# A change to a kernel

A Trainium2 kernel in raw Bass. Each change is traced through the code before it is run; then its result is given, and at the end why.

## The inputs

From the reference program:

~~~python
kernel_name = 'mk_xattn_ffn_d1_seqx_r8_db92a5'
~~~

The reference program's inputs, by name, type and shape:

~~~text
x: float32 [8, 128, 512]
ctx_4096: float32 [8, 128, 512]
L0_xattn_Wq: float32 [512, 4096]
L0_xattn_Wk: float32 [512, 512]
L0_xattn_Wv: float32 [512, 512]
L0_xattn_Wo: float32 [4096, 512]
L0_ffn_weight: float32 [512, 512]
L0_ffn_bias: float32 [512]
L0_ffn_gate_w: float32 [8, 512]
L0_ffn_in_channel_scale: float32 [8, 512]
L0_ffn_out_channel_scale: float32 [8, 512]
~~~

## The kernel

This version passes the check below. Parts that the changes do not touch are left out, as marked.

~~~python
import concourse.bass as bass
from concourse import mybir
from contextlib import ExitStack
HI, LO = 0, 1
TERMS = ((HI, HI), (HI, LO), (LO, HI))
def xattn_ffn(nc, x, ctx, wq, wk, wv, wo, ffn_w, ffn_b, gate_w, in_cs, out_cs, out):
    fp32 = mybir.dt.float32
    f32r = mybir.dt.float32r
    ALU = mybir.AluOpType
    ACT = mybir.ActivationFunctionType
    AX = mybir.AxisListType
    P = 128
    B, T, D = x.shape
    HC = D // P
    HEADS = wq.shape[1] // P
    G = wk.shape[1] // P
    QH = 4
    QUADS = HEADS // G // QH
    KEYS = 2 * T
    KC = KEYS // P
    E = gate_w.shape[0]
    HALF = 4
    NHALF = B // HALF
    UNITS = NHALF * QH
    PRE_UNITS = 2 * B + 2 * G * NHALF
    SCALE = float(P) ** -0.5
    EPS = 1e-5
    OS = 4
    LEAD = 4
    NB = KEYS // 32
    QB = P // 32
    es = ExitStack()
    with es:
        def sb(stack, name, shape, dt=fp32):
            return stack.enter_context(nc.sbuf_tensor(name, shape, dt))
        def sem(name):
            return es.enter_context(nc.semaphore(name))
        k_park = nc.dram_tensor("k_park", (G, P, B, 2, KEYS), fp32).ap()
        v_park = nc.dram_tensor("v_park", (G, P, B, 2, KC, P), fp32).ap()
        p_park = nc.dram_tensor("p_park", (4, P, NB * QH * 32), fp32).ap()
        xT = sb(es, "xT", [P, 2, HC, B * T], f32r)
        acc = sb(es, "acc", [P, B, D])
# ... lines 43 to 90 left out
        z_buf = raw_b[:, 0:2]
        z_pair = wq_pair[:, LO].rearrange("p (n s) (c t) -> p n s c t", n=2, c=HC)
        bank = [es.enter_context(nc.psum_tensor(f"bank{i}", [P, 512], fp32)) for i in range(8)]
        s_bank, t_bank, proj_bank = bank[0:2], bank[2:4], bank[6:8]
        av_bank, wo_bank = bank[4], bank[5]
        router_bank = t_bank * (B // 2)
        oscale_bank = [proj_bank[0]] * (B - 1) + [av_bank]
        prod_bank = [proj_bank[1]] * (B - 4) + [s_bank[0], s_bank[1], proj_bank[1], s_bank[0]]
        x_in = [sem(f"x_in{b}") for b in range(B)]
        c_in = [sem(f"c_in{b}") for b in range(B)]
        wv_in = [sem(f"wv_in{c}") for c in range(HC)]
# ... lines 102 to 113 left out
        stats_ready, mv_ready, rstd_ready, rstd_step, y_ready = (
            sem(n) for n in ("stats_ready", "mv_ready", "rstd_ready", "rstd_step", "y_ready"))
# ... lines 116 to 118 left out
        s_ready, max_ready, exp_ready, rsum_ready, prob_ready, turned, p_parked, p_in = (
            [sem(f"{n}{p}") for p in range(2)]
            for n in ("s_ready", "max_ready", "exp_ready", "rsum_ready", "prob_ready", "turned",
                      "p_parked", "p_in"))
        p_hi, p_lo, av_ready, o_hi, o_lo, wo_ready, wo_free, acc_ready = (
            sem(n) for n in ("p_hi", "p_lo", "av_ready", "o_hi", "o_lo", "wo_ready", "wo_free",
                             "acc_ready"))
# ... lines 126 to 133 left out
            sem(n) for n in ("routet_ready", "routet_copied", "iscale_ready", "oscale_ready",
                             "oscale_copied"))
        route_hi = sem("route_hi")
        z_ready, z_hi, z_lo, ffn_ready, scaled_ready, bias_added, out_ready, last_out_ready = (
            sem(n) for n in ("z_ready", "z_hi", "z_lo", "ffn_ready", "scaled_ready", "bias_added",
                             "out_ready", "last_out_ready"))
        block = es.enter_context(nc.Block())
        def count(g, per_quad, qd, k):
            return g * (QUADS * per_quad) + (per_quad * qd + k)
        def quad_after(g, qd, k):
            return (g, qd + k) if qd + k < QUADS else (g + 1, qd + k - QUADS)
        def step_after(g, qd, t, k):
            return (g, qd, t + k) if t + k < B else (*quad_after(g, qd, 1), t + k - B)
        def pairs(g, qd, t):
            return g * (QUADS * B // 2) + (B // 2 * qd + t // 2 + 1)
        def head_cols(h):
            return slice(h * P, (h + 1) * P)
        def steps(g, qd, k):
            return g * (QUADS * B) + (B * qd + k + 1)
        def open_loop(engine, *semaphores):
            for s in semaphores:
                engine.sem_inc(s, 1)
        @block.sync
        def _(sp):
# ... lines 158 to 171 left out
            def load_kv(g, b):
                sp.dma_start(words(kg[:, b, :, :]), k_park[bass.ds(g, 1), :, b, :, :].rearrange(
                    "a p s k -> p (a s) k")).then_inc(k_in[b], 16)
                sp.dma_start(words(vg[:, b, :, :, :]), v_park[bass.ds(g, 1), :, b, :, :, :].rearrange(
                    "a p s c k -> p (a s) c k")).then_inc(v_in[b], 16)
# ... lines 177 to 216 left out
            def park_p(g, qd, t):
                for p in range(2):
                    sp.wait_ge(turned[p], steps(g, qd, t + 1))
                sp.dma_start(p_park[t % 4], p_turned[:, t % 2].rearrange("p k h q -> p (k h q)")
                             ).then_inc(p_parked[t % 2], 16)
            def fetch_p(g, qd, t, first=False):
                sp.wait_ge(p_parked[t % 2], 16 * pairs(g, qd, t))
                if not first:
                    sp.wait_ge(av_ready, steps(g, qd, t - 1))
                rows = p_park[t % 4].rearrange("(i r) e -> r i e", r=32)
                for j in range(QB):
                    sp.dma_start(
                        words(p_low[32 * j:32 * (j + 1), t % 2]).rearrange("r i c q -> r i (c q)"),
                        rows[:, :, j * KC * QH * 32:(j + 1) * KC * QH * 32]).then_inc(p_in[t % 2], 16)
            for b in range(LEAD):
                load_kv(0, b)
            for t in range(LEAD - 1):
                park_p(0, 0, t)
                if t < 2:
                    fetch_p(0, 0, t, first=True)
                load_kv(0, LEAD + t)
            load_kv(0, B - 1)
            def step(g, qd, t, last):
                final = last and qd == QUADS - 1
                if not (final and t + 2 >= B):
                    fetch_p(*step_after(g, qd, t, 2))
                if not (final and t + LEAD - 1 >= B):
                    park_p(*step_after(g, qd, t, LEAD - 1))
                if t == 1 and not final:
                    sp.wait_ge(wo_lo, count(g, 2, qd, 2))
                    sp.wait_ge(wo_lo_pool, count(g, 2, qd, 2))
# ... lines 248 to 256 left out
                if qd == QUADS - 1 and not last:
                    for p in range(2):
                        sp.wait_ge(s_ready[p], steps(g, qd, t + 1))
                    sp.wait_ge(av_ready, steps(g, qd, t + 1))
                    load_kv(g + 1, t)
            def group(g, last):
                for qd in range(QUADS):
                    for t in range(B):
                        step(g, qd, t, last)
# ... lines 266 to 275 left out
        def _(pool):
# ... lines 277 to 316 left out
            def normalise(g, qd, t, p):
                pool.wait_ge(exp_ready[p], steps(g, qd, t + 1))
                pool.wait_ge(rsum_ready[p], steps(g, qd, t + 1))
                nc.gpsimd.tensor_tensor(prob[:, p], prob[:, p],
                                        rsum[:, p].unsqueeze(2).to_broadcast([P, 2, KEYS]),
                                        ALU.mult).then_inc(prob_ready[p], 1)
            def bias_add(b):
                pool.wait_ge(y_ready, B + b + 1)
                nc.gpsimd.tensor_tensor(acc[:, b], acc[:, b], bias_b[:, :], ALU.add
                                        ).then_inc(bias_added, 1)
            def ffn_add(b):
                pool.wait_ge(scaled_ready, b + 1)
                pool.wait_ge(bias_added, b + 1)
                nc.gpsimd.tensor_tensor(acc[:, b], acc[:, b], oscale[:, b % OS], ALU.add
                                        ).then_inc(out_ready, 1)
            def p_rest(g, qd, t):
                pool.wait_ge(p_hi, steps(g, qd, t + 1))
                part = p_low[:, t % 2].rearrange("p i c q -> p (i c q)")
                nc.gpsimd.tensor_tensor(part, part.bitcast(fp32),
                                        p_high[:, t % 2].rearrange("p i c q -> p (i c q)"),
                                        ALU.subtract).then_inc(p_lo, 1)
            def wq_rest(g, qd, h):
                cols = head_cols(h)
                pool.wait_ge(wq_hi, count(g, QH, qd, h + 1))
                nc.gpsimd.tensor_tensor(wq_pair[:, LO, :, cols], raw_a[:, :, cols],
                                        wq_pair[:, HI, :, cols], ALU.subtract).then_inc(wq_lo, 1)
            def wo_rest(g, qd, h):
                pool.wait_ge(wo_hi, count(g, QH, qd, h + 1))
                nc.gpsimd.tensor_tensor(wo_pair[:, LO, h, :], raw_b[:, h, :], wo_pair[:, HI, h, :],
                                        ALU.subtract).then_inc(wo_lo_pool, 1)
            def step(g, qd, t, last):
                final = last and qd == QUADS - 1
                if not (final and t + LEAD - 1 >= B):
                    normalise(*step_after(g, qd, t, LEAD - 1), 1)
                if t == 0:
                    wo_rest(g, qd, 1)
                if not (final and t + 1 >= B):
                    p_rest(*step_after(g, qd, t, 1))
                if t == 0:
                    wo_rest(g, qd, 3)
                if t >= B - 3 and not last:
                    wq_rest(*quad_after(g, qd, 2), t - (B - 3))
                if t == 1 and not final:
                    wq_rest(*quad_after(g, qd, 1), 3)
                if final and t >= 1:
                    make_rstd(B + t - 1)
                if final and t >= 2:
                    bias_add(t - 2)
                if not (final and t + LEAD >= B):
                    normalise(*step_after(g, qd, t, LEAD), 0)
                if final and t >= 3:
                    ffn_add(t - 3)
            def group(g, last):
                for qd in range(QUADS):
                    for t in range(B):
                        step(g, qd, t, last)
            for t in range(LEAD - 1):
                for p in range(2):
                    normalise(0, 0, t, p)
            for h in range(3):
                wq_rest(0, 1, h)
            normalise(0, 0, LEAD - 1, 0)
            p_rest(0, 0, 0)
            with pool.Fori(0, G - 1) as g:
                group(g, False)
            pool.memset(route3[:, :], 0.0).then_inc(route3_zeroed, 1)
            pool.wait_ge(bias_in, 16)
            group(G - 1, True)
            make_rstd(2 * B - 1)
            bias_add(B - 2)
            bias_add(B - 1)
            for b in range(B - 3, B - 1):
                ffn_add(b)
        @block.scalar
        def _(act):
            open_loop(act, *exp_ready, p_hi, o_hi)
# ... lines 393 to 448 left out
            def q_half(g, qd, u, first=False):
                half, h = divmod(u, QH)
                act.wait_ge(proj_ready, count(g, UNITS, qd, PRE_UNITS + u + 1))
                if not first:
                    act.wait_ge(s_ready[h // 2], steps(g, qd, HALF * (half + 1) - B))
                nc.scalar.activation(qT[:, HI, h, half * 512:(half + 1) * 512],
                                     proj_bank[u % 2][:, :], ACT.Copy, scale=SCALE
                                     ).then_inc(proj_hi, 1)
            def exps(g, qd, t, p):
                act.wait_ge(max_ready[p], steps(g, qd, t + 1))
                act.wait_ge(turned[p], steps(g, qd, t))
                for j in range(2):
                    ins = nc.scalar.activation(prob[:, p, j], s_bank[p][:, j * KEYS:(j + 1) * KEYS],
                                               ACT.Exp, bias=nmax[:, p, j:j + 1],
                                               accum_out=esum[:, p, j:j + 1])
                ins.then_inc(exp_ready[p], 1)
            def p_half(g, qd, t):
                act.wait_ge(p_in[t % 2], 16 * QB * pairs(g, qd, t))
                copy(p_high[:, t % 2].rearrange("p i c q -> p (i c q)"),
                     p_low[:, t % 2].bitcast(fp32).rearrange("p i c q -> p (i c q)")).then_inc(p_hi, 1)
            def wq_half(g, qd, h):
                cols = head_cols(h)
                if h == 0:
                    act.wait_ge(wq_in, 16 * count(g, 1, qd, 1))
                act.wait_ge(proj_ready, count(g, UNITS, qd, PRE_UNITS + QH + h + 1 - UNITS))
                copy(wq_pair[:, HI, :, cols], raw_a[:, :, cols]).then_inc(wq_hi, 1)
            def wo_half(g, qd, h):
                if h == 0:
                    act.wait_ge(wo_in, 16 * count(g, 1, qd, 1))
                if h < QH - 1:
                    act.wait_ge(wo_free, count(g, QH - 1, qd, h + 1))
                else:
                    act.wait_ge(wo_ready, steps(g, qd, 0))
                split_hi(wo_pair, raw_b, h, wo_hi)
# ... lines 483 to 487 left out
            def sgn_copy(c):
                act.wait_ge(sgnt_ready, c + 1)
                copy(sgnT[:, c, :], proj_bank[c % 2][:, :]).then_inc(sgnt_copied, 1)
            def routet_copy(b):
                act.wait_ge(routet_ready, b + 1)
                act.wait_ge(oscale_ready, b)
                copy(routeT[:, :], router_bank[b][:, 0:T]).then_inc(routet_copied, 1)
            def oscale_copy(b):
                act.wait_ge(oscale_ready, b + 1)
                if b >= OS:
                    act.wait_ge(out_ready, b - OS + 1)
                copy(oscale[:, b % OS], oscale_bank[b][:, :]).then_inc(oscale_copied, 1)
            def z_half(b):
                act.wait_ge(z_ready, b + 1)
                if b >= 2:
                    act.wait_ge(ffn_ready, b - 1)
                copy(z_pair[:, b % 2, HI], z_buf[:, b % 2].rearrange("p (c t) -> p c t", c=HC)
                     ).then_inc(z_hi, 1)
            def yt_copy(b):
                act.wait_ge(yt_ready, b + 1)
                if b >= 2:
                    act.wait_ge(z_ready, b - 1)
                    act.wait_ge(logit_ready, b - 1)
                copy(yT[:, b % 2], router_bank[b][:, :].rearrange("p (c t) -> p c t", c=HC)
                     ).then_inc(yt_copied, 1)
            def gate_exp(b):
                act.wait_ge(gmax_ready, b + 1)
                nc.scalar.activation(gexp[:, :], router_bank[b][:, 0:E], ACT.Exp, bias=gmax[:, :],
                                     accum_out=gsum[:, :]).then_inc(gexp_ready, 1)
            def step(g, qd, t, last):
                final, b = last and qd == QUADS - 1, t - 2
                ahead = None if final and t + LEAD >= B else step_after(g, qd, t, LEAD)
                if not (final and t + 1 >= B):
                    p_half(*step_after(g, qd, t, 1))
                if t == 0:
                    wo_half(g, qd, 0)
                    wo_half(g, qd, 1)
                o_half(g, qd, t)
                if t == 0:
                    wo_half(g, qd, 2)
                    wo_half(g, qd, 3)
                if final and b >= 1:
                    z_half(b - 1)
                if ahead:
                    exps(*ahead, 0)
                if t >= B - 3 and not last:
                    wq_half(*quad_after(g, qd, 2), t - (B - 3))
                if t == 1 and not final:
                    wq_half(*quad_after(g, qd, 1), 3)
                if not final:
                    q_half(*quad_after(g, qd, 1), t)
                if final and t == 1:
                    for c in range(HC):
                        sgn_copy(c)
                if final and b >= 0:
                    yt_copy(b)
                if ahead:
                    exps(*ahead, 1)
                if final and b >= 0:
                    gate_exp(b)
                    routet_copy(b)
                    oscale_copy(b)
            def group(g, last):
                for qd in range(QUADS):
                    for t in range(B):
                        step(g, qd, t, last)
            for u in range(QH):
                q_half(0, 0, u, first=True)
            for t in range(LEAD):
                exps(0, 0, t, 0)
                if t < LEAD - 1:
                    exps(0, 0, t, 1)
                q_half(0, 0, QH + t, first=True)
            for h in range(3):
                wq_half(0, 1, h)
            exps(0, 0, LEAD - 1, 1)
            p_half(0, 0, 0)
            with act.Fori(0, G - 1) as g:
                group(g, False)
            group(G - 1, True)
            z_half(B - 3)
            yt_copy(B - 2)
            gate_exp(B - 2)
            routet_copy(B - 2)
            yt_copy(B - 1)
            oscale_copy(B - 2)
            gate_exp(B - 1)
            z_half(B - 2)
            routet_copy(B - 1)
            oscale_copy(B - 1)
            z_half(B - 1)
        @block.vector
        def _(dve):
# ... lines 581 to 640 left out
            def q_rest(g, qd, u):
                half, h = divmod(u, QH)
                dve.wait_ge(proj_hi, count(g, UNITS, qd, PRE_UNITS + u + 1))
                cols = slice(half * 512, (half + 1) * 512)
                nc.vector.scalar_tensor_tensor(qT[:, LO, h, cols], proj_bank[u % 2][:, :], SCALE,
                                               qT[:, HI, h, cols], ALU.mult, ALU.subtract
                                               ).then_inc(proj_lo, 1)
            def row_max(g, qd, t, p):
                dve.wait_ge(s_ready[p], steps(g, qd, t + 1))
                nc.vector.tensor_reduce(nmax[:, p], s_bank[p][:, :].rearrange(
                    "p (h k) -> p h k", h=2), AX.X, ALU.max, negate=True).then_inc(max_ready[p], 1)
            def row_recip(g, qd, t, p):
                dve.wait_ge(exp_ready[p], steps(g, qd, t + 1))
                dve.wait_ge(prob_ready[p], steps(g, qd, t))
                nc.vector.reciprocal(rsum[:, p], esum[:, p]).then_inc(rsum_ready[p], 1)
            def turn(g, qd, t, p, first=False):
                dve.wait_ge(prob_ready[p], steps(g, qd, t + 1))
                if not first:
                    dve.wait_ge(p_parked[t % 2], 16 * pairs(g, qd, t) - 16)
                nc.vector.transpose(
                    p_turned[:, t % 2, :, 2 * p:2 * p + 2, :].rearrange("p k h q -> p h k q"),
                    prob[:, p].rearrange("p h (k e) -> p h k e", e=32)).then_inc(turned[p], 1)
            def wo_rest(g, qd, h):
                dve.wait_ge(wo_hi, count(g, QH, qd, h + 1))
                subtract(wo_pair[:, LO, h, :], raw_b[:, h, :], wo_pair[:, HI, h, :]).then_inc(wo_lo, 1)
            def accumulate(g, qd, t):
                dve.wait_ge(wo_ready, steps(g, qd, t + 1))
                nc.vector.tensor_tensor(acc[:, t], wo_bank[:, :], acc[:, t], ALU.add
                                        ).then_inc(acc_ready, 1)
            def o_rest(g, qd, t):
                dve.wait_ge(o_hi, steps(g, qd, t + 1))
                subtract(oT[:, LO].rearrange("p h (i q) -> p h i q", i=QB),
                         av_bank[:, :].rearrange("p (i h q) -> p h i q", i=QB, h=QH),
                         oT[:, HI].rearrange("p h (i q) -> p h i q", i=QB)).then_inc(o_lo, 1)
# ... lines 675 to 685 left out
            def ffn_stats(b):
                dve.wait_ge(acc_ready, steps(G - 1, QUADS - 1, b + 1))
                layer_stats(B + b, b)
            def ffn_norm(b):
                if b >= 2:
                    dve.wait_ge(yt_ready, b - 1)
                layer_norm(B + b, b)
            def z_make(b):
                dve.wait_ge(iscale_ready, b + 1)
                if b == 0:
                    dve.wait_ge(wo_lo_pool, count(G - 1, 2, QUADS - 1, 2))
                elif b >= 2:
                    dve.wait_ge(z_lo, b - 1)
                nc.vector.tensor_tensor(z_buf[:, b % 2], router_bank[b][:, :],
                                        yT[:, b % 2].rearrange("p c t -> p (c t)"), ALU.mult
                                        ).then_inc(z_ready, 1)
            def z_rest(b):
                dve.wait_ge(z_hi, b + 1)
                subtract(z_pair[:, b % 2, LO], z_buf[:, b % 2].rearrange("p (c t) -> p c t", c=HC),
                         z_pair[:, b % 2, HI]).then_inc(z_lo, 1)
            def gate_max(b):
                dve.wait_ge(logit_ready, b + 1)
                if b >= 1:
                    dve.wait_ge(gexp_ready, b)
                nc.vector.tensor_reduce(gmax[:, :], router_bank[b][:, 0:E], AX.X, ALU.max, negate=True
                                        ).then_inc(gmax_ready, 1)
# ... lines 712 to 725 left out
            def ffn_scale(b):
                dve.wait_ge(ffn_ready, b + 1)
                dve.wait_ge(oscale_copied, b + 1)
                nc.vector.tensor_tensor(oscale[:, b % OS], prod_bank[b][:, :], oscale[:, b % OS], ALU.mult
                                        ).then_inc(scaled_ready, 1)
            def last_out(b):
                dve.wait_ge(scaled_ready, b + 1)
                dve.wait_ge(bias_added, b + 1)
                nc.vector.tensor_tensor(acc[:, b], acc[:, b], oscale[:, b % OS], ALU.add
                                        ).then_inc(last_out_ready, 1)
            def step(g, qd, t, last):
                final, b = last and qd == QUADS - 1, t - 2
                ahead = None if final and t + LEAD >= B else step_after(g, qd, t, LEAD)
                if not (final and t + LEAD - 1 >= B):
                    row_recip(*step_after(g, qd, t, LEAD - 1), 1)
                if t == 0:
                    wo_rest(g, qd, 0)
                if ahead:
                    row_max(*ahead, 0)
                o_rest(g, qd, t)
                if not (final and t + LEAD - 1 >= B):
                    turn(*step_after(g, qd, t, LEAD - 1), 1)
                if t == 0:
                    wo_rest(g, qd, 2)
                if final and b >= 1:
                    z_rest(b - 1)
                if final and b >= 0:
                    ffn_norm(b)
                if ahead:
                    row_recip(*ahead, 0)
                if not final:
                    q_rest(*quad_after(g, qd, 1), t)
                if last and not final and t >= B - HC:
                    sgn(t - (B - HC))
                if final and b >= 1:
                    ffn_scale(b - 1)
                if ahead:
                    row_max(*ahead, 1)
                    turn(*ahead, 0)
                if final and b >= 0:
                    gate_max(b)
                    gate_route(b)
                accumulate(g, qd, t)
                if final:
                    ffn_stats(t)
                if final and b >= 0:
                    z_make(b)
            def group(g, last):
                for qd in range(QUADS):
                    if last and qd == QUADS - 1:
                        dve.wait_ge(route3_zeroed, 1)
                    for t in range(B):
                        step(g, qd, t, last)
            for u in range(QH):
                q_rest(0, 0, u)
            for t in range(LEAD):
# ... lines 782 to 787 left out
                turn(0, 0, t, 0, first=t < 2)
                if t < LEAD - 1:
                    turn(0, 0, t, 1, first=t < 2)
            with dve.Fori(0, G - 1) as g:
                group(g, False)
            group(G - 1, True)
            z_rest(B - 3)
            ffn_norm(B - 2)
            gate_max(B - 2)
            gate_route(B - 2)
            ffn_norm(B - 1)
            ffn_scale(B - 3)
            z_make(B - 2)
            gate_max(B - 1)
            z_rest(B - 2)
            gate_route(B - 1)
            ffn_scale(B - 2)
            z_make(B - 1)
# ... lines 806 to 809 left out
        def _(pe):
# ... lines 811 to 875 left out
            def q_unit(g, qd, u, first=False):
                half, h = divmod(u, QH)
                if half == 0:
                    pe.wait_ge(wq_lo, count(g, QH, qd, QH if first else h + 1))
                pe.wait_ge(proj_lo, count(g, UNITS, qd, PRE_UNITS + u - 1))
                product(proj_bank[u % 2][:, :],
                        lambda s, c: wq_pair[:, s, c, h * P:(h + 1) * P],
                        lambda s, c: xT[:, s, c, half * 512:(half + 1) * 512], HC
                        ).then_inc(proj_ready, 1)
# ... lines 885 to 937 left out
            def y_transpose(b):
                pe.wait_ge(y_ready, B + b + 1)
                if b >= 2:
                    pe.wait_ge(z_ready, b - 1)
                for c in range(HC):
                    last = nc.tensor.transpose(router_bank[b][:, c * T:(c + 1) * T],
                                               y[:, b % 2, c * P:(c + 1) * P], ident[:, :])
                last.then_inc(yt_ready, 1)
            def logits(b):
                pe.wait_ge(yt_copied, b + 1)
                for c in range(HC):
                    last = nc.tensor.matmul(router_bank[b][:, 0:E], yT[:, b % 2, c, :],
                                            gateT[:, c, :], start=(c == 0), stop=(c == HC - 1))
                last.then_inc(logit_ready, 1)
            def route_transpose(b):
                pe.wait_ge(route_ready, b + 1)
                nc.tensor.transpose(router_bank[b][:, 0:T], route3[:, :], ident[:, :]
                                    ).then_inc(routet_ready, 1)
            def channel_scales(b):
                pe.wait_ge(routet_copied, b + 1)
                for c in range(HC):
                    last = nc.tensor.matmul(router_bank[b][:, c * T:(c + 1) * T],
                                            scales[:, 0, c * P:(c + 1) * P], routeT[:, :],
                                            start=True, stop=True)
                last.then_inc(iscale_ready, 1)
                if b == 0:
                    pe.wait_ge(sgnt_copied, HC)
                elif b < B - 1:
                    pe.wait_ge(oscale_copied, b)
                else:
                    pe.wait_ge(o_lo, steps(G - 1, QUADS - 1, B))
                nc.tensor.matmul(oscale_bank[b][:, :], routeT[:, :], scales[:, 1, :], start=True,
                                 stop=True).then_inc(oscale_ready, 1)
            def ffn_product(b, parts=(HI, LO)):
                for s in parts:
                    if s == LO:
                        pe.wait_ge(z_lo, b + 1)
                    else:
                        if b == 0:
                            pe.wait_ge(sgnt_copied, HC)
                        elif b < B - 4:
                            pe.wait_ge(scaled_ready, b)
                        elif b < B - 2:
                            pe.wait_ge(exp_ready[b - (B - 4)], steps(G - 1, QUADS - 1, B))
                        elif b == B - 2:
                            pe.wait_ge(scaled_ready, B - 4)
                        else:
                            pe.wait_ge(scaled_ready, B - 3)
                        pe.wait_ge(z_hi, b + 1)
                    for c in range(HC):
                        last = nc.tensor.matmul(prod_bank[b][:, :], z_pair[:, b % 2, s, c, :],
                                                sgnT[:, c, :], start=(s == HI and c == 0),
                                                stop=(s == LO and c == HC - 1))
                    if s == LO:
                        last.then_inc(ffn_ready, 1)
            def step(g, qd, t, last):
                final, b = last and qd == QUADS - 1, t - 2
                ahead = None if final and t + LEAD >= B else step_after(g, qd, t, LEAD)
                attend(g, qd, t)
                if final and t == 1:
                    sgn_transpose(0)
                    sgn_transpose(1)
                if ahead:
                    scores(*ahead, 0)
                if not final:
                    q_unit(*quad_after(g, qd, 1), t)
                if final and b >= 1:
                    ffn_product(b - 1, (HI,))
                if final and b >= 0:
                    y_transpose(b)
                if final and b >= 1:
                    ffn_product(b - 1, (LO,))
                if ahead:
                    scores(*ahead, 1)
                if final and b >= 0:
                    logits(b)
                project_out(g, qd, t, (0, 1))
                if final and t == 1:
                    sgn_transpose(2)
                    sgn_transpose(3)
                if final and b >= 0:
                    route_transpose(b)
                project_out(g, qd, t, (2, 3))
                if final and b >= 0:
                    channel_scales(b)
            def group(g, last):
                for qd in range(QUADS):
                    for t in range(B):
                        step(g, qd, t, last)
            for u in range(QH):
                q_unit(0, 0, u, first=True)
            for t in range(LEAD):
                for p in range(2):
                    scores(0, 0, t, p)
                q_unit(0, 0, QH + t)
            pe.wait_ge(gatet_copied, 1)
            with pe.Fori(0, G - 1) as g:
                group(g, False)
            pe.wait_ge(scales_ready, 1)
            group(G - 1, True)
            y_transpose(B - 2)
            logits(B - 2)
            ffn_product(B - 3)
            route_transpose(B - 2)
            y_transpose(B - 1)
            channel_scales(B - 2)
            logits(B - 1)
            ffn_product(B - 2)
            route_transpose(B - 1)
            channel_scales(B - 1)
            ffn_product(B - 1)
_INS = ["x", "ctx_4096", "L0_xattn_Wq", "L0_xattn_Wk", "L0_xattn_Wv", "L0_xattn_Wo", "L0_ffn_weight",
        "L0_ffn_bias", "L0_ffn_gate_w", "L0_ffn_in_channel_scale", "L0_ffn_out_channel_scale"]
def kernel(**inputs):
# ... lines 1052 to 1056 left out
    for name in _INS:
        a = np.ascontiguousarray(inputs[name])
        arrays[f"in_{name}"] = a
        args.append(nc.dram_tensor(f"in_{name}", a.shape, mybir.dt.from_np(a.dtype),
                                   kind="ExternalInput").ap())
    args.append(nc.dram_tensor("out_y", arrays["in_x"].shape, mybir.dt.float32,
# ... lines 1063 to 1067 left out
~~~

## The check

Each version is built for the chip and then run in the instruction-level simulator with its race detector on. The run must end, and the outputs must be finite and agree with the reference within bounds. A version can fail by a data race, a semaphore race, a deadlock, NaN or inf, wrong values, a read of memory that it has not written, or a refusal by the build. The simulator fills memory that was never written with NaN and refuses most reads of bytes that still belong to an earlier tile. The race detector takes semaphore waits and drains, with what follows from them, as order. Queue order serves between TensorE's matmuls and transposes, except in the row-tile case below; on another engine it does not order a compute instruction's write after an earlier compute instruction's read, whatever the distance. It also counts as data races, when nothing orders them, two engines on one PSUM bank and 32-partition quadrant, reads included; two matmuls from different row tiles of one tiling mode into one bank and quadrant; and two Pool instructions in which different Q7 cores both read or both write the same 16 partitions, the cores being counted from each operand's start partition. A wait on an engine's compute instruction covers its earlier compute instructions. Most reads of SBUF or PSUM bytes last written under another tensor's name are refused, padding included.

## Change 1, to the kernel above

~~~diff
--- before.py
+++ after.py
@@ -26,7 +26,8 @@
     SCALE = float(P) ** -0.5
     EPS = 1e-5
     OS = 4
-    LEAD = 4
+    LEAD = 3
+    POOL_Z = 3
     NB = KEYS // 32
     QB = P // 32
     es = ExitStack()
@@ -94,8 +95,8 @@
         s_bank, t_bank, proj_bank = bank[0:2], bank[2:4], bank[6:8]
         av_bank, wo_bank = bank[4], bank[5]
         router_bank = t_bank * (B // 2)
-        oscale_bank = [proj_bank[0]] * (B - 1) + [av_bank]
-        prod_bank = [proj_bank[1]] * (B - 4) + [s_bank[0], s_bank[1], proj_bank[1], s_bank[0]]
+        oscale_bank = [proj_bank[0]] * B
+        prod_bank = [proj_bank[1]] * (B - 2) + [s_bank[0], s_bank[1]]
         x_in = [sem(f"x_in{b}") for b in range(B)]
         c_in = [sem(f"c_in{b}") for b in range(B)]
         wv_in = [sem(f"wv_in{c}") for c in range(HC)]
@@ -134,6 +135,7 @@
             sem(n) for n in ("routet_ready", "routet_copied", "iscale_ready", "oscale_ready",
                              "oscale_copied"))
         route_hi = sem("route_hi")
+        z_lo_pool = sem("z_lo_pool")
         z_ready, z_hi, z_lo, ffn_ready, scaled_ready, bias_added, out_ready, last_out_ready = (
             sem(n) for n in ("z_ready", "z_hi", "z_lo", "ffn_ready", "scaled_ready", "bias_added",
                              "out_ready", "last_out_ready"))
@@ -150,6 +152,11 @@
             return slice(h * P, (h + 1) * P)
         def steps(g, qd, k):
             return g * (QUADS * B) + (B * qd + k + 1)
+        def z_rest_done(engine, b):
+            if b < POOL_Z:
+                engine.wait_ge(z_lo_pool, b + 1)
+            else:
+                engine.wait_ge(z_lo, b - POOL_Z + 1)
         def open_loop(engine, *semaphores):
             for s in semaphores:
                 engine.sem_inc(s, 1)
@@ -228,20 +235,19 @@
                     sp.dma_start(
                         words(p_low[32 * j:32 * (j + 1), t % 2]).rearrange("r i c q -> r i (c q)"),
                         rows[:, :, j * KC * QH * 32:(j + 1) * KC * QH * 32]).then_inc(p_in[t % 2], 16)
-            for b in range(LEAD):
+            for b in range(LEAD + 1):
                 load_kv(0, b)
             for t in range(LEAD - 1):
                 park_p(0, 0, t)
-                if t < 2:
-                    fetch_p(0, 0, t, first=True)
-                load_kv(0, LEAD + t)
-            load_kv(0, B - 1)
+                fetch_p(0, 0, t, first=True)
+                load_kv(0, LEAD + 1 + t)
+            for b in range(2 * LEAD, B):
+                load_kv(0, b)
             def step(g, qd, t, last):
                 final = last and qd == QUADS - 1
-                if not (final and t + 2 >= B):
-                    fetch_p(*step_after(g, qd, t, 2))
-                if not (final and t + LEAD - 1 >= B):
-                    park_p(*step_after(g, qd, t, LEAD - 1))
+                ahead = None if final and t + LEAD - 1 >= B else step_after(g, qd, t, LEAD - 1)
+                if ahead:
+                    park_p(*ahead)
                 if t == 1 and not final:
                     sp.wait_ge(wo_lo, count(g, 2, qd, 2))
                     sp.wait_ge(wo_lo_pool, count(g, 2, qd, 2))
@@ -259,6 +265,8 @@
                         sp.wait_ge(s_ready[p], steps(g, qd, t + 1))
                     sp.wait_ge(av_ready, steps(g, qd, t + 1))
                     load_kv(g + 1, t)
+                if ahead:
+                    fetch_p(*ahead)
             def group(g, last):
                 for qd in range(QUADS):
                     for t in range(B):
@@ -344,49 +352,73 @@
                 pool.wait_ge(wo_hi, count(g, QH, qd, h + 1))
                 nc.gpsimd.tensor_tensor(wo_pair[:, LO, h, :], raw_b[:, h, :], wo_pair[:, HI, h, :],
                                         ALU.subtract).then_inc(wo_lo_pool, 1)
+            def z_rest(b):
+                pool.wait_ge(z_hi, b + 1)
+                nc.gpsimd.tensor_tensor(z_pair[:, b % 2, LO],
+                                        z_buf[:, b % 2].rearrange("p (c t) -> p c t", c=HC),
+                                        z_pair[:, b % 2, HI], ALU.subtract).then_inc(z_lo_pool, 1)
             def step(g, qd, t, last):
-                final = last and qd == QUADS - 1
-                if not (final and t + LEAD - 1 >= B):
-                    normalise(*step_after(g, qd, t, LEAD - 1), 1)
+                normalise(*step_after(g, qd, t, LEAD - 1), 1)
                 if t == 0:
                     wo_rest(g, qd, 1)
-                if not (final and t + 1 >= B):
-                    p_rest(*step_after(g, qd, t, 1))
+                p_rest(*step_after(g, qd, t, 1))
                 if t == 0:
                     wo_rest(g, qd, 3)
                 if t >= B - 3 and not last:
                     wq_rest(*quad_after(g, qd, 2), t - (B - 3))
-                if t == 1 and not final:
+                if t == 1 and not (last and qd == QUADS - 1):
                     wq_rest(*quad_after(g, qd, 1), 3)
-                if final and t >= 1:
-                    make_rstd(B + t - 1)
-                if final and t >= 2:
-                    bias_add(t - 2)
-                if not (final and t + LEAD >= B):
-                    normalise(*step_after(g, qd, t, LEAD), 0)
-                if final and t >= 3:
-                    ffn_add(t - 3)
+                normalise(*step_after(g, qd, t, LEAD), 0)
+            def final_step(t):
+                g, qd = G - 1, QUADS - 1
+                if t + LEAD - 1 < B:
+                    normalise(g, qd, t + LEAD - 1, 1)
+                make_rstd(B + t - 1)
+                if t + 1 < B:
+                    p_rest(g, qd, t + 1)
+                if t + LEAD < B:
+                    normalise(g, qd, t + LEAD, 0)
+                if 0 <= t - 2 < POOL_Z:
+                    z_rest(t - 2)
+                if t == 5:
+                    bias_add(0)
+                    ffn_add(0)
+                    bias_add(1)
+                if t == 6:
+                    ffn_add(1)
+                    bias_add(2)
+                    ffn_add(2)
+                if t == 7:
+                    bias_add(3)
+                    ffn_add(3)
+                    bias_add(4)
+                    ffn_add(4)
             def group(g, last):
                 for qd in range(QUADS):
                     for t in range(B):
-                        step(g, qd, t, last)
+                        if last and qd == QUADS - 1 and t > 0:
+                            final_step(t)
+                        else:
+                            step(g, qd, t, last)
             for t in range(LEAD - 1):
                 for p in range(2):
                     normalise(0, 0, t, p)
-            for h in range(3):
-                wq_rest(0, 1, h)
+            wq_rest(0, 1, 0)
             normalise(0, 0, LEAD - 1, 0)
+            wq_rest(0, 1, 1)
             p_rest(0, 0, 0)
+            wq_rest(0, 1, 2)
             with pool.Fori(0, G - 1) as g:
                 group(g, False)
             pool.memset(route3[:, :], 0.0).then_inc(route3_zeroed, 1)
             pool.wait_ge(bias_in, 16)
             group(G - 1, True)
             make_rstd(2 * B - 1)
-            bias_add(B - 2)
-            bias_add(B - 1)
-            for b in range(B - 3, B - 1):
-                ffn_add(b)
+            bias_add(5)
+            ffn_add(5)
+            bias_add(7)
+            bias_add(6)
+            ffn_add(6)
         @block.scalar
         def _(act):
             open_loop(act, *exp_ready, p_hi, o_hi)
@@ -515,10 +547,8 @@
                 nc.scalar.activation(gexp[:, :], router_bank[b][:, 0:E], ACT.Exp, bias=gmax[:, :],
                                      accum_out=gsum[:, :]).then_inc(gexp_ready, 1)
             def step(g, qd, t, last):
-                final, b = last and qd == QUADS - 1, t - 2
-                ahead = None if final and t + LEAD >= B else step_after(g, qd, t, LEAD)
-                if not (final and t + 1 >= B):
-                    p_half(*step_after(g, qd, t, 1))
+                final, ahead = last and qd == QUADS - 1, step_after(g, qd, t, LEAD)
+                p_half(*step_after(g, qd, t, 1))
                 if t == 0:
                     wo_half(g, qd, 0)
                     wo_half(g, qd, 1)
@@ -526,31 +556,49 @@
                 if t == 0:
                     wo_half(g, qd, 2)
                     wo_half(g, qd, 3)
-                if final and b >= 1:
-                    z_half(b - 1)
-                if ahead:
-                    exps(*ahead, 0)
+                if final:
+                    sgn_copy(0)
+                    sgn_copy(1)
+                exps(*ahead, 0)
                 if t >= B - 3 and not last:
                     wq_half(*quad_after(g, qd, 2), t - (B - 3))
                 if t == 1 and not final:
                     wq_half(*quad_after(g, qd, 1), 3)
                 if not final:
                     q_half(*quad_after(g, qd, 1), t)
-                if final and t == 1:
-                    for c in range(HC):
-                        sgn_copy(c)
-                if final and b >= 0:
-                    yt_copy(b)
-                if ahead:
-                    exps(*ahead, 1)
-                if final and b >= 0:
-                    gate_exp(b)
-                    routet_copy(b)
-                    oscale_copy(b)
+                exps(*ahead, 1)
+                if final:
+                    sgn_copy(2)
+                    sgn_copy(3)
+            def final_step(t):
+                g, qd = G - 1, QUADS - 1
+                if t + 1 < B:
+                    p_half(g, qd, t + 1)
+                o_half(g, qd, t)
+                if t >= 2:
+                    routet_copy(t - 2)
+                    oscale_copy(t - 2)
+                if t + LEAD < B:
+                    exps(g, qd, t + LEAD, 0)
+                    if t < 3:
+                        exps(g, qd, t + LEAD, 1)
+                if t < 3:
+                    if t == 2:
+                        z_half(0)
+                    yt_copy(t - 1)
+                else:
+                    yt_copy(t - 1)
+                    z_half(t - 2)
+                    if t + LEAD < B:
+                        exps(g, qd, t + LEAD, 1)
+                gate_exp(t - 1)
             def group(g, last):
                 for qd in range(QUADS):
                     for t in range(B):
-                        step(g, qd, t, last)
+                        if last and qd == QUADS - 1 and t > 0:
+                            final_step(t)
+                        else:
+                            step(g, qd, t, last)
             for u in range(QH):
                 q_half(0, 0, u, first=True)
             for t in range(LEAD):
@@ -558,21 +606,20 @@
                 if t < LEAD - 1:
                     exps(0, 0, t, 1)
                 q_half(0, 0, QH + t, first=True)
-            for h in range(3):
-                wq_half(0, 1, h)
+            wq_half(0, 1, 0)
+            wq_half(0, 1, 1)
             exps(0, 0, LEAD - 1, 1)
             p_half(0, 0, 0)
+            wq_half(0, 1, 2)
+            q_half(0, 0, QH + LEAD, first=True)
             with act.Fori(0, G - 1) as g:
                 group(g, False)
             group(G - 1, True)
-            z_half(B - 3)
-            yt_copy(B - 2)
-            gate_exp(B - 2)
             routet_copy(B - 2)
+            oscale_copy(B - 2)
+            z_half(B - 2)
             yt_copy(B - 1)
-            oscale_copy(B - 2)
             gate_exp(B - 1)
-            z_half(B - 2)
             routet_copy(B - 1)
             oscale_copy(B - 1)
             z_half(B - 1)
@@ -695,7 +742,7 @@
                 if b == 0:
                     dve.wait_ge(wo_lo_pool, count(G - 1, 2, QUADS - 1, 2))
                 elif b >= 2:
-                    dve.wait_ge(z_lo, b - 1)
+                    z_rest_done(dve, b - 2)
                 nc.vector.tensor_tensor(z_buf[:, b % 2], router_bank[b][:, :],
                                         yT[:, b % 2].rearrange("p c t -> p (c t)"), ALU.mult
                                         ).then_inc(z_ready, 1)
@@ -730,52 +777,66 @@
                                         ).then_inc(scaled_ready, 1)
             def last_out(b):
                 dve.wait_ge(scaled_ready, b + 1)
-                dve.wait_ge(bias_added, b + 1)
+                dve.wait_ge(bias_added, B)
                 nc.vector.tensor_tensor(acc[:, b], acc[:, b], oscale[:, b % OS], ALU.add
                                         ).then_inc(last_out_ready, 1)
             def step(g, qd, t, last):
-                final, b = last and qd == QUADS - 1, t - 2
-                ahead = None if final and t + LEAD >= B else step_after(g, qd, t, LEAD)
-                if not (final and t + LEAD - 1 >= B):
-                    row_recip(*step_after(g, qd, t, LEAD - 1), 1)
+                final, ahead = last and qd == QUADS - 1, step_after(g, qd, t, LEAD)
+                row_recip(*step_after(g, qd, t, LEAD - 1), 1)
                 if t == 0:
                     wo_rest(g, qd, 0)
-                if ahead:
-                    row_max(*ahead, 0)
+                row_max(*ahead, 0)
                 o_rest(g, qd, t)
-                if not (final and t + LEAD - 1 >= B):
-                    turn(*step_after(g, qd, t, LEAD - 1), 1)
+                turn(*step_after(g, qd, t, LEAD - 1), 1)
                 if t == 0:
                     wo_rest(g, qd, 2)
-                if final and b >= 1:
-                    z_rest(b - 1)
-                if final and b >= 0:
-                    ffn_norm(b)
-                if ahead:
-                    row_recip(*ahead, 0)
+                row_recip(*ahead, 0)
                 if not final:
                     q_rest(*quad_after(g, qd, 1), t)
                 if last and not final and t >= B - HC:
                     sgn(t - (B - HC))
-                if final and b >= 1:
-                    ffn_scale(b - 1)
-                if ahead:
-                    row_max(*ahead, 1)
-                    turn(*ahead, 0)
-                if final and b >= 0:
-                    gate_max(b)
-                    gate_route(b)
+                row_max(*ahead, 1)
+                turn(*ahead, 0)
                 accumulate(g, qd, t)
                 if final:
                     ffn_stats(t)
-                if final and b >= 0:
-                    z_make(b)
+            def final_step(t):
+                g, qd = G - 1, QUADS - 1
+                if t + LEAD - 1 < B:
+                    row_recip(g, qd, t + LEAD - 1, 1)
+                o_rest(g, qd, t)
+                if t + LEAD - 1 < B:
+                    turn(g, qd, t + LEAD - 1, 1)
+                if t >= 3:
+                    ffn_scale(t - 3)
+                if t + LEAD < B:
+                    row_max(g, qd, t + LEAD, 0)
+                    if t < 3:
+                        row_max(g, qd, t + LEAD, 1)
+                ffn_norm(t - 1)
+                if t >= 2:
+                    z_make(t - 2)
+                if t + LEAD < B:
+                    row_recip(g, qd, t + LEAD, 0)
+                    if t >= 3:
+                        row_max(g, qd, t + LEAD, 1)
+                if t - 2 >= POOL_Z:
+                    z_rest(t - 2)
+                if t + LEAD < B:
+                    turn(g, qd, t + LEAD, 0)
+                gate_max(t - 1)
+                gate_route(t - 1)
+                accumulate(g, qd, t)
+                ffn_stats(t)
             def group(g, last):
                 for qd in range(QUADS):
                     if last and qd == QUADS - 1:
                         dve.wait_ge(route3_zeroed, 1)
                     for t in range(B):
-                        step(g, qd, t, last)
+                        if last and qd == QUADS - 1 and t > 0:
+                            final_step(t)
+                        else:
+                            step(g, qd, t, last)
             for u in range(QH):
                 q_rest(0, 0, u)
             for t in range(LEAD):
@@ -788,18 +849,15 @@
                 turn(0, 0, t, 0, first=t < 2)
                 if t < LEAD - 1:
                     turn(0, 0, t, 1, first=t < 2)
+            q_rest(0, 0, QH + LEAD)
             with dve.Fori(0, G - 1) as g:
                 group(g, False)
             group(G - 1, True)
-            z_rest(B - 3)
-            ffn_norm(B - 2)
-            gate_max(B - 2)
-            gate_route(B - 2)
-            ffn_norm(B - 1)
             ffn_scale(B - 3)
             z_make(B - 2)
+            ffn_norm(B - 1)
+            z_rest(B - 2)
             gate_max(B - 1)
-            z_rest(B - 2)
             gate_route(B - 1)
             ffn_scale(B - 2)
             z_make(B - 1)
@@ -962,27 +1020,21 @@
                 last.then_inc(iscale_ready, 1)
                 if b == 0:
                     pe.wait_ge(sgnt_copied, HC)
-                elif b < B - 1:
+                else:
                     pe.wait_ge(oscale_copied, b)
-                else:
-                    pe.wait_ge(o_lo, steps(G - 1, QUADS - 1, B))
                 nc.tensor.matmul(oscale_bank[b][:, :], routeT[:, :], scales[:, 1, :], start=True,
                                  stop=True).then_inc(oscale_ready, 1)
             def ffn_product(b, parts=(HI, LO)):
                 for s in parts:
                     if s == LO:
-                        pe.wait_ge(z_lo, b + 1)
+                        z_rest_done(pe, b)
                     else:
                         if b == 0:
                             pe.wait_ge(sgnt_copied, HC)
-                        elif b < B - 4:
+                        elif b < B - 2:
                             pe.wait_ge(scaled_ready, b)
-                        elif b < B - 2:
-                            pe.wait_ge(exp_ready[b - (B - 4)], steps(G - 1, QUADS - 1, B))
-                        elif b == B - 2:
-                            pe.wait_ge(scaled_ready, B - 4)
                         else:
-                            pe.wait_ge(scaled_ready, B - 3)
+                            pe.wait_ge(exp_ready[b - (B - 2)], steps(G - 1, QUADS - 1, B))
                         pe.wait_ge(z_hi, b + 1)
                     for c in range(HC):
                         last = nc.tensor.matmul(prod_bank[b][:, :], z_pair[:, b % 2, s, c, :],
@@ -991,58 +1043,67 @@
                     if s == LO:
                         last.then_inc(ffn_ready, 1)
             def step(g, qd, t, last):
-                final, b = last and qd == QUADS - 1, t - 2
-                ahead = None if final and t + LEAD >= B else step_after(g, qd, t, LEAD)
+                final, ahead = last and qd == QUADS - 1, step_after(g, qd, t, LEAD)
                 attend(g, qd, t)
-                if final and t == 1:
+                if final:
                     sgn_transpose(0)
                     sgn_transpose(1)
-                if ahead:
-                    scores(*ahead, 0)
+                scores(*ahead, 0)
                 if not final:
                     q_unit(*quad_after(g, qd, 1), t)
-                if final and b >= 1:
-                    ffn_product(b - 1, (HI,))
-                if final and b >= 0:
-                    y_transpose(b)
-                if final and b >= 1:
-                    ffn_product(b - 1, (LO,))
-                if ahead:
-                    scores(*ahead, 1)
-                if final and b >= 0:
-                    logits(b)
-                project_out(g, qd, t, (0, 1))
-                if final and t == 1:
+                scores(*ahead, 1)
+                if final:
                     sgn_transpose(2)
                     sgn_transpose(3)
-                if final and b >= 0:
-                    route_transpose(b)
+                project_out(g, qd, t, (0, 1, 2, 3))
+            def final_step(t):
+                g, qd = G - 1, QUADS - 1
+                attend(g, qd, t)
+                if t >= 2:
+                    route_transpose(t - 2)
+                if t >= 3:
+                    ffn_product(t - 3)
+                if t >= 2:
+                    channel_scales(t - 2)
+                if t + LEAD < B:
+                    scores(g, qd, t + LEAD, 0)
+                    scores(g, qd, t + LEAD, 1)
+                if t >= 3:
+                    y_transpose(t - 1)
+                project_out(g, qd, t, (0, 1))
+                if t < 3:
+                    y_transpose(t - 1)
+                else:
+                    logits(t - 1)
                 project_out(g, qd, t, (2, 3))
-                if final and b >= 0:
-                    channel_scales(b)
+                if t < 3:
+                    logits(t - 1)
             def group(g, last):
                 for qd in range(QUADS):
                     for t in range(B):
-                        step(g, qd, t, last)
+                        if last and qd == QUADS - 1 and t > 0:
+                            final_step(t)
+                        else:
+                            step(g, qd, t, last)
             for u in range(QH):
                 q_unit(0, 0, u, first=True)
             for t in range(LEAD):
                 for p in range(2):
                     scores(0, 0, t, p)
                 q_unit(0, 0, QH + t)
+            q_unit(0, 0, QH + LEAD)
             pe.wait_ge(gatet_copied, 1)
             with pe.Fori(0, G - 1) as g:
                 group(g, False)
             pe.wait_ge(scales_ready, 1)
             group(G - 1, True)
-            y_transpose(B - 2)
-            logits(B - 2)
+            route_transpose(B - 2)
             ffn_product(B - 3)
-            route_transpose(B - 2)
+            channel_scales(B - 2)
             y_transpose(B - 1)
-            channel_scales(B - 2)
+            ffn_product(B - 2, (HI,))
             logits(B - 1)
-            ffn_product(B - 2)
+            ffn_product(B - 2, (LO,))
             route_transpose(B - 1)
             channel_scales(B - 1)
             ffn_product(B - 1)
~~~

### Trace

1. The diff, hunk by hunk.
 - LEAD goes 4 to 3, and POOL_Z = 3 is new.
 - `oscale_bank` becomes bank 6 for every b. `prod_bank` becomes bank 7 for b 0..5, then banks 0 and 1.
 - Semaphore `z_lo_pool` and helper `z_rest_done` are new.
 - SP: prologue `load_kv` is regrouped, and `fetch_p` moves to the end of the step, for the step just parked.
 - Pool: `z_rest` and `final_step` are new, with regrouped `bias_add`/`ffn_add` on `acc`, `oscale`, `bias_added`, `out_ready`. The tail is rewritten.
 - ACT: `final_step`, `sgn_copy` in step 0, `q_half(0, 0, QH + LEAD)`, reordered tail.
 - DVE: `last_out` waits for B, `final_step`, `q_rest(0, 0, 7)`, reordered tail.
 - PE: waits of `channel_scales` and `ffn_product`, `final_step`, `q_unit(0, 0, 7)`, reordered tail.

2. SP prologue, B = 8 (two halves of 4, UNITS 8). Loads are b 0..3, then 4 (t=0), 5 (t=1), then `range(6, 8)`: each b once. Parks 0 and 1 and fetches 0 and 1 precede the loop. Step t handles t+2, so step 0 starts at 2 and step 5 of the last quad ends at 7. Nothing is skipped.

3. Does `fetch_p(s)` overwrite a live `p_low` slot? `steps(g, qd, s-1)` is s. The family of waits `steps(.., t+1)` for step t equals t+2, hence one opening increment, so value s means attends 0..s-2 are done. Slot s%2 was last used by s-2. Closed. Park s reuses `p_park[s % 4]`, read by fetch s-4. SP has earlier waited for attend s-3 in fetch s-1, whose inputs had landed. Closed.

4. Does moving the fetch behind the waits at t = 1 close a cycle? SP waits there for `wo_lo` and `wo_lo_pool`, made in DVE and Pool step 0. Fetch 2 was issued in SP step 0, so p_half(2) and p_rest(2), needed by step 1 of ACT and Pool, are supplied. `load_kv(g+1, t)` waits for attend t, the same as the later fetch t+2. The omitted `load_wq`/`load_wo` calls cannot be checked.

5. Units. Prologue q units are 0..3, 4, 5, 6, then 7 on PE, ACT and DVE (the DVE loop body is partly left out). `wq_half(0,1,h)` waits for PRE_UNITS + 5 + h, i.e. unit 4+h. For h = 2 that is unit 6, issued before. `q_half(next, 0)` needs scores of step 3, p = 0; PE step 0 now issues `scores(3, 0)` before `q_unit(next, 0)`. ACT places exps(3, 0) before q_half. No cycle.

6. Router banks. b even uses bank 2, b odd bank 3. `y_transpose(2)` at step 3 waits `z_ready` 1, so z_make(0) has finished with bank 2. Its chain covers gate_exp(0) and routet_copy(0): route, transpose, copy, scales, z_make. For b = 6 in step 7 the wait is 5, z_make(4), issued in DVE step 6. Closed as far as `gate_route` is visible.

7. Oscale and product banks. Bank 6: b = 0 waits `sgnt_copied` 4, later b waits `oscale_copied` b, now also for b = 7. Bank 7: b 1..5 waits `scaled_ready` b. b = 6 and 7 wait for exps of step 7 on s_bank 0 and 1, and those exps follow row_max. Closed.

8. The z remainders. Pool takes b 0, 1, 2 in steps 2, 3, 4; DVE takes b = 3..6 in steps 5..7 and the tail. The helper asks `z_lo_pool` 1..3, then `z_lo` 1..5. z_rest(0): z_half(0) in ACT step 2 needs z_make(0), DVE step 2, which needs channel_scales(0), PE step 2. ffn_product(0) is at PE step 3. Closed.

9. Oscale slots. oscale_copy(4), ACT step 6, waits `out_ready` 1, from ffn_add(0) in Pool step 5, whose `scaled_ready` 1 comes from DVE step 3. oscale_copy(5) in step 7 needs ffn_add(1), Pool step 6. oscale_copy(7) needs ffn_add(3), Pool step 7. No hang here.

10. `bias_added` counts against chunks. Each `ffn_add(b)` waits `bias_added, b + 1`, which presumes bias adds run in chunk order.
 - Step 5: bias 0 (count 1), ffn_add 0 (waits 1), bias 1 (2).
 - Step 6: ffn_add 1 (waits 2), bias 2 (3), ffn_add 2 (waits 3).
 - Step 7: bias 3 (4), ffn_add 3, bias 4 (5), ffn_add 4.
 - Tail: bias 5 (6), ffn_add 5 waits 6: matches. Then `bias_add(7)` brings 7, `bias_add(6)` brings 8, and `ffn_add(6)` waits for 7.

11. What does value 7 prove? It is reached by bias_add(7). bias_add(6), the writer of `acc[:, 6]`, is the eighth. So `ffn_add(6)` reads and rewrites `acc[:, 6]` with its immediate predecessor on Pool possibly unfinished.

12. Does another wait close it? `ffn_add(6)` also waits `scaled_ready` 7, from ffn_scale(6). That waits for `ffn_ready` 7 and `oscale_copied` 7; oscale_copy(6) waits `out_ready` 3. None of these follows bias_add(6), issued after all of Pool's earlier work. The `y_ready` waits come before bias_add(6) and say nothing of its completion. No drain is printed. The Trainium skill's GPSIMD Engine Reference says completion does not hold back the next Pool instruction. There each core reads only its own partitions, so stale data on silicon is less clear, but the check counts only waits and drains as order outside TensorE. The pair stays unordered on every schedule.

13. `last_out(7)` waits for B = 8, which does cover the reversed order; for b = 7 that number equals the old b + 1. The DVE side is sound; only Pool's ffn_add(6) is short.

14. Weighing. Queue progress, banks and z counts close where visible. The certain fault is the read and write of `acc[:, 6]` by ffn_add(6) against bias_add(6)'s write, behind a count that bias_add(7) satisfies. The values may come out right, so the forecast is a report of a data race late in the run.

Verdict before the run: it fails with a data race (chance of passing: 6 in 100).

### Result

The version failed with a data race.

~~~text
RaceCondition: Single-core race (core 0)
READ(acc) without proper synchronization with prior op WRITE(acc) which is Pool instruction #367, but this READ is only synchronized with Pool instructions through #366.
Prior Instruction I-1520 :  PL TensorTensor wait:S[y_ready]>=15 out=[dt.float32@acc_set+3072:[[4096, 128], [1, 512]]] in=[dt.float32@acc_set+3072:[[4096, 128], [1, 512]], dt.float32@bias_b_set:[[512, 128], [1, 512]]] op=AluOpType.add  update:S[bias_added]++1
Current Instruction I-1523 :  PL TensorTensor wait:S[bias_added]>=7 out=[dt.float32@acc_set+3072:[[4096, 128], [1, 512]]] in=[dt.float32@acc_set+3072:[[4096, 128], [1, 512]], dt.float32@oscale_set+1024:[[2048, 128], [1, 512]]] op=AluOpType.add  update:S[out_ready]++1
~~~

## Trying a fix

Step 11 found it: instruction I-1523 is `ffn_add(6)`, waiting `bias_added` >= 7; Pool #367, I-1520, is `bias_add(6)`, which makes 8. The wait must ask for 8. Raising it keeps the changed order; `ffn_add(0)` to `ffn_add(5)` and `last_out` already match.

~~~diff
--- before.py
+++ after.py
@@ -335,5 +335,5 @@
             def ffn_add(b):
                 pool.wait_ge(scaled_ready, b + 1)
-                pool.wait_ge(bias_added, b + 1)
+                pool.wait_ge(bias_added, b + 1 if b < B - 2 else B)
                 nc.gpsimd.tensor_tensor(acc[:, b], acc[:, b], oscale[:, b % OS], ALU.add
                                         ).then_inc(out_ready, 1)
~~~

With B = 8, `ffn_add(6)` waits for the eighth increment, made by `bias_add(6)` itself, so its read and write of `acc[:, 6]` are ordered. Both bias adds stand before it on Pool and need only `y_ready`, so no cycle arises. Chunks 0 to 5 keep their counts. The remaining risk is a later fault in the rewritten tail or the left-out lines, hidden until now; the printed waits there look closed, so passing is likely. Chance of passing: 91 in 100.

The patched version passed the check.

The run confirms that a wait for 8 orders `ffn_add(6)` after `bias_add(6)` in the check; the patched version was not run on a chip. The patch cures the fault at its own wait and adds no order beyond that, since both bias adds already stand before it on Pool. It keeps the changed order and gives up no other part of the change. For chunks 0 to 5 the wait is unchanged, and `last_out` already asks for B.

## Why change 1 failed

The rule comes from the stated check: Pool queue order does not order a read after an earlier write, while a wait does, and where the chunks' Pool calls share one counting semaphore, a wait on it covers a chunk's call only if that chunk's increment is among those counted. Before the change the bias adds ran in chunk order, which made `b + 1` the right count.

Harm on a chip is unclear (not run). Both operands cover the same 128 partitions, so each Q7 core rereads its own; the GPSIMD Engine Reference warns of partitions that a different core wrote.

The trace in hindsight. The forecast was right. Steps 10 and 11 decided it, and step 12 checked the remaining waits correctly. One range is wrong: step 8 says "DVE takes b = 3..6", yet its own `z_lo` counts 1..5 need b = 3..7, the last one presumably in the left-out DVE tail. Steps 4, 5 and 6 rest partly on left-out `load_wq`/`load_wo` calls, the DVE loop body and `gate_route`. The patched version's pass settles those doubts for the check alone, since it keeps those lines. It also bears out step 13 in the check: the reversed order stays, and `last_out` waits for all 8.

To carry over. When Pool calls that share a counting semaphore are reordered, recount which call produces each value: a wait of `b + 1` covers chunk b only if its increment is among the first b + 1, and the check takes no Pool queue order in its place.
